# A change to a kernel

A Trainium2 kernel in Tile for eight cores. Each change is traced through the code before it is run; then its result is given, and at the end why.

## The reference

~~~python
import numpy as np
import jax
import jax.numpy as jnp
def _softmax(x, axis=-1):
    return jax.nn.softmax(x, axis=axis)
def _gelu(x):
    return jax.nn.gelu(x, approximate=True)
def _silu(x):
    return jax.nn.silu(x)
def _sigmoid(x):
    return jax.nn.sigmoid(x)
def _layernorm(x, axis=-1, eps=1e-05):
    m = jnp.mean(x, axis=axis, keepdims=True)
    v = jnp.var(x, axis=axis, keepdims=True)
    return (x - m) / jnp.sqrt(v + eps)
def _scatter_add(tgt, idx, src, axis=0):
    return tgt.at[idx].add(src)
def _segment_sum(src, seg, n):
    return jax.ops.segment_sum(src, seg, n)
kernel_name = 'mk_adj_resnorm_d2_adj_r2_43287d'
def setup_float32(seed: int=0):
    np.random.seed(seed)
    _w = jnp.asarray
    def _rec_inputs():
        import jax
        import jax.numpy as jnp
        _gk = jax.random.key(0)
        x = 7.22e-05 + 1 * jax.random.normal(jax.random.fold_in(_gk, 1), (64, 128, 256), jnp.float32)
        _a = jax.random.bernoulli(jax.random.fold_in(_gk, 2), 0.015625, (128, 128))
        _a = jnp.logical_or(_a, jnp.swapaxes(_a, -1, -2))
        _a = jnp.logical_or(_a, jnp.eye(128, dtype=bool))
        _af = _a.astype(jnp.float32)
        adj = _af
        return (x, adj)
    x, adj = _rec_inputs()
    def _L0_gnn_setup():
        import jax, jax.numpy as jnp
        import numpy as np
        B, N, D = (8, 1024, 256)
        key = jax.random.key(0)
        k1, k2, k3, k4, k5 = jax.random.split(key, 5)
        neuron_states = jax.random.normal(k1, (B, N, D), dtype=jnp.float32)
        adjacency = jax.random.randint(k2, (N, N), 0, 2).astype(jnp.float32)
        scale = 1.0 / np.sqrt(D)
        Wq = jax.random.normal(k3, (D, D), dtype=jnp.float32) * scale
        Wk = jax.random.normal(k4, (D, D), dtype=jnp.float32) * scale
        Wv = jax.random.normal(k5, (D, D), dtype=jnp.float32) * scale
        return {'neuron_states': neuron_states, 'adjacency': adjacency, 'Wq': Wq, 'Wk': Wk, 'Wv': Wv}
    _L0_gnn_all = _L0_gnn_setup()
    _L0_gnn_in = {k: v for k, v in _L0_gnn_all.items() if k in ('Wq', 'Wk', 'Wv')}
    del _L0_gnn_all
    def _L1_gnn_setup():
        import jax, jax.numpy as jnp
        import numpy as np
        B, N, D, H = (16, 1025, 256, 8)
        LN_EPS = 1e-05
        def _make_mask(key, n):
            n_proto = n - 1
            adj = jax.random.bernoulli(key, 0.03, (n_proto, n_proto)).astype(jnp.float32)
            adj = jnp.clip(adj + adj.T + jnp.eye(n_proto, dtype=jnp.float32), 0.0, 1.0)
            mask = jnp.zeros((n, n), dtype=jnp.float32)
            mask = mask.at[0, :].set(1.0).at[:, 0].set(1.0)
            mask = mask.at[1:, 1:].set(adj)
            return mask
        key = jax.random.key(0)
        ks = jax.random.split(key, 7)
        s = 1.0 / np.sqrt(D)
        return {'x': jax.random.normal(ks[0], (B, N, D), dtype=jnp.float32), 'w_qkv': jax.random.uniform(ks[1], (D, 3 * D), dtype=jnp.float32, minval=-s, maxval=s), 'w_proj': jax.random.uniform(ks[2], (D, D), dtype=jnp.float32, minval=-s, maxval=s), 'b_proj': jnp.zeros((D,), dtype=jnp.float32), 'ln_gamma': jnp.ones((D,), dtype=jnp.float32), 'ln_beta': jnp.zeros((D,), dtype=jnp.float32), 'attn_mask': _make_mask(ks[3], N)}
    _L1_gnn_all = _L1_gnn_setup()
    _L1_gnn_in = {k: v for k, v in _L1_gnn_all.items() if k in ('w_qkv', 'w_proj', 'b_proj', 'ln_gamma', 'ln_beta')}
    del _L1_gnn_all
    return {'x': x, 'adj': adj, 'L0_gnn_Wq': _L0_gnn_in['Wq'], 'L0_gnn_Wk': _L0_gnn_in['Wk'], 'L0_gnn_Wv': _L0_gnn_in['Wv'], 'L1_gnn_w_qkv': _L1_gnn_in['w_qkv'], 'L1_gnn_w_proj': _L1_gnn_in['w_proj'], 'L1_gnn_b_proj': _L1_gnn_in['b_proj'], 'L1_gnn_ln_gamma': _L1_gnn_in['ln_gamma'], 'L1_gnn_ln_beta': _L1_gnn_in['ln_beta']}
def reference_float32(x, adj, L0_gnn_Wq, L0_gnn_Wk, L0_gnn_Wv, L1_gnn_w_qkv, L1_gnn_w_proj, L1_gnn_b_proj, L1_gnn_ln_gamma, L1_gnn_ln_beta):
    import jax
    import jax.numpy as jnp
    def _L0_gnn_ref(neuron_states, adjacency, Wq, Wk, Wv):
        import jax, jax.numpy as jnp
        import numpy as np
        B, N, D = (8, 1024, 256)
        q = jnp.einsum('bnd,ed->bne', neuron_states, Wq)
        k = jnp.einsum('bnd,ed->bne', neuron_states, Wk)
        v = jnp.einsum('bnd,ed->bne', neuron_states, Wv)
        rel = jnp.einsum('bnd,bmd->bnm', q, k)
        rel = adjacency.T[None, :, :] * rel
        rel = rel / jnp.linalg.norm(rel, axis=2, keepdims=True)
        return jnp.einsum('bnm,bmd->bnd', rel, v)
    def _L1_gnn_ref(x, w_qkv, w_proj, b_proj, ln_gamma, ln_beta, attn_mask):
        import jax, jax.numpy as jnp
        import numpy as np
        B, N, D, H = (16, 1025, 256, 8)
        LN_EPS = 1e-05
        def _make_mask(key, n):
            n_proto = n - 1
            adj = jax.random.bernoulli(key, 0.03, (n_proto, n_proto)).astype(jnp.float32)
            adj = jnp.clip(adj + adj.T + jnp.eye(n_proto, dtype=jnp.float32), 0.0, 1.0)
            mask = jnp.zeros((n, n), dtype=jnp.float32)
            mask = mask.at[0, :].set(1.0).at[:, 0].set(1.0)
            mask = mask.at[1:, 1:].set(adj)
            return mask
        b, n, d = x.shape
        hd = d // H
        scale = hd ** (-0.5)
        qkv = (x @ w_qkv).reshape(b, n, 3, H, hd).transpose(2, 0, 3, 1, 4)
        q, k, v = (qkv[0], qkv[1], qkv[2])
        attn = jnp.einsum('bhnd,bhmd->bhnm', q, k) * scale
        attn = jnp.where(attn_mask[None, None] == 0, -jnp.inf, attn)
        attn = jax.nn.softmax(attn, axis=-1)
        o = jnp.einsum('bhnm,bhmd->bhnd', attn, v).transpose(0, 2, 1, 3).reshape(b, n, d)
        o = o @ w_proj + b_proj
        mu = jnp.mean(o, axis=-1, keepdims=True)
        var = jnp.mean(jnp.square(o - mu), axis=-1, keepdims=True)
        ln = (o - mu) * jax.lax.rsqrt(var + LN_EPS) * ln_gamma + ln_beta
        return o + ln
    x = _layernorm(x + _L0_gnn_ref(x, adj, L0_gnn_Wq, L0_gnn_Wk, L0_gnn_Wv), axis=-1)
    x = _layernorm(x + _L1_gnn_ref(x, L1_gnn_w_qkv, L1_gnn_w_proj, L1_gnn_b_proj, L1_gnn_ln_gamma, L1_gnn_ln_beta, adj), axis=-1)
    return x
_drawn_inputs = setup_float32
def setup_float32(seed=0):
    import zlib
    import numpy as np
    out = dict(_drawn_inputs(seed))
    spreads = {'L1_gnn_b_proj': (0.0, 0.1), 'L1_gnn_ln_gamma': (1.0, 0.2), 'L1_gnn_ln_beta': (0.0, 0.1)}
    factors = {}
    for name, (base, spread) in spreads.items():
        noise = np.random.default_rng([zlib.crc32(name.encode()), seed]).standard_normal(out[name].shape)
        drawn = base * np.exp(spread * noise) if base else spread * noise
        out[name] = jnp.asarray(drawn.astype(out[name].dtype))
    for name, factor in factors.items():
        out[name] = (out[name] * factor).astype(out[name].dtype)
    return out
def setup_inputs():
    return {k: jnp.asarray(v).astype(jnp.bfloat16) for k, v in setup_float32(0).items()}
def reference(**inputs):
    out = reference_float32(**{k: v.astype(jnp.float32) for k, v in inputs.items()})
    return jax.tree.map(lambda v: v.astype(jnp.bfloat16), out)
~~~

## The kernel

This version passes the check below. Parts that the changes do not touch are left out, as marked.

~~~python
import numpy as np
import ml_dtypes
from concourse import bass, libnrt, mybir
F32 = mybir.dt.float32
BF = mybir.dt.bfloat16
ALU = mybir.AluOpType
ACTF = mybir.ActivationFunctionType
NB = 8
NP = 4
D = 256
H = 8
HD = 32
EPS = 1e-5
NEG = -1e30
PE, ACT, DVE, POOL = "PE", "ACT", "DVE", "POOL"
LETTER = {"P": PE, "A": ACT, "D": DVE, "O": POOL}
COL = 0.5
SLACK = 0.15
OFFS = (0.0,3.0,6.0,9.0)
SHOW = True
POOLB = (2, 2, 2, 0)
SAFE = 3600.0 * HD / (D * D)
GOFF = 8.0
PLAN = """
xt1c2:-1410.97:A nc0:-1171.01:D e2_2:-1107.44:A r0:-1086.85:P ot1:-928.80:P grow:-910.88:P grt:-908.25:P v1c3:-836.19:A ve10:-763.57:O q3:-754.23:P
rm2:-748.89:D f1_2:-736.19:A em2_0:-720.60:D tt1_1:-696.32:D e3_0:-669.33:A e00_3:-666.81:A otc0:-657.87:D q2:-643.17:P vc2:-642.86:A pa1_1:-628.69:P
xt1c3:-626.14:D gat7:-625.17:O rm0:-621.03:D rsq0:-614.07:O xt0:-614.00:P ve21_3:-612.47:O otc2:-608.16:D y0_2:-602.70:D q0:-584.08:P gat6:-583.24:O
f0_0:-572.67:D rn2:-559.79:O n0:-556.87:P ctrc2:-550.69:A pj1:-518.80:P f0_2:-516.75:D e3_1:-515.04:A qc1:-508.40:A k2:-489.26:P xt1:-482.71:P
ve3:-475.24:O y0_0:-469.78:D e1_0:-468.05:A otc1:-453.07:D tt1_3:-448.80:D av1_2:-446.77:P ve20_3:-433.30:O ctr1:-431.41:P on0:-425.65:D
f1_3:-412.78:D rn3:-409.11:O pa1_0:-407.41:P o2:-401.62:P b20:-400.19:D rsq1:-387.77:A ve1:-385.77:O zc1:-383.25:A nm1:-379.53:D pa1_3:-356.60:P
av1_3:-344.18:P zc0:-341.59:A v0:-339.47:P vc0:-339.47:A b22:-333.45:D on2:-326.70:D av1_0:-326.18:P dg2:-323.97:D pj0_3:-299.40:P z2:-291.09:P
o0:-287.58:P v10:-276.62:P adjt:-264.52:P gat3:-253.88:O r1:-248.32:P v2:-247.07:P y1_0:-244.04:D ve21:-221.32:O nm1_3:-214.91:D e20_3:-211.53:A
pa0_0:-202.42:P dg0:-201.48:D e2_1:-189.24:A e2_0:-188.96:A tt0_2:-182.66:D em3_0:-181.07:O kc1:-175.32:D f1_1:-173.78:A cmat:-165.75:D q1:-165.24:P
ot2:-160.96:P gat4:-160.53:O ot1_3:-154.46:P em2_2:-150.75:O em2_1:-145.74:D e3_2:-144.85:A n3:-130.11:P z0:-124.50:P nm0:-121.08:D nc1:-118.28:D
sc0:-114.11:P y0_1:-113.45:D k1:-108.91:P adjc:-106.61:D otc0_3:-97.14:A e0_0:-93.99:A rsq3:-90.11:O ve20:-84.21:O zc3:-70.00:A tt0_1:-58.99:D
ot0:-51.18:P f1_0:-49.23:A sq1_2:-48.00:A e30_3:-39.79:A k3:-36.85:P xt1c0:-34.73:A xtc1:-32.48:A rn1:-25.23:O ctrc1:-22.20:A k0:-21.71:P xt2:-19.19:P
xt12:-18.82:P tt0_0:-13.13:D v1c1:-8.15:D r3:-8.04:P b20_3:11.82:D b21:13.52:D qc0:14.38:A ve10_3:15.21:O gat0:17.12:O wvt:18.33:P kc3:22.59:A
sq1_1:24.69:A nc3:73.65:D nc2:74.66:D qc2:91.01:D sq1_0:95.18:A e10_3:98.62:A av0_3:100.72:P e0_1:110.96:A v11:111.68:P rm3:114.90:D sq0_3:115.46:A
gat2:116.92:O ve0:141.35:O dg1:146.36:D e1_2:150.03:A nm0_3:152.48:D warm:155.57:P ve22:156.31:O bt:157.51:P safe:159.88:D o3:161.51:P btc:165.12:A
v1:166.80:P gat1:168.32:O pa0_3:175.59:P r2:195.72:P pj0:212.97:P sc1:217.53:P pj2:222.72:P xt13:226.82:P ve11_3:229.84:O xt3:232.03:P mb:232.52:D
e01_3:235.79:A ve12:236.92:O tt1_2:244.25:D pj1_3:248.04:P sq0_2:253.45:A tt1_0:254.17:D grm:266.88:D qc3:270.11:D e31_3:279.87:A vc3:282.16:A
av0_2:282.28:P zc2:286.34:A n1:302.33:P av1_1:312.52:P dg3:314.44:D z3:317.73:P xt1c1:318.35:A av0_0:319.13:P rm1:327.64:D em3_1:343.18:O
y1_1:344.48:D sc3:352.50:P ctrc0:356.71:A y0_3:357.10:D v1c2:361.05:A z1:368.61:P xt10:368.80:P pa0_1:377.39:P f0_3:381.02:A gat5:385.30:O
xtc0:386.06:D pa1_2:391.14:P v1c0:398.27:A ctr2:403.28:P rs:407.29:A sq0_0:429.63:A e0_2:440.02:A on1:448.84:D o1:456.17:P gram:477.15:P xtc2:479.81:D
otc1_3:488.11:A nm2:494.12:D y1_2:494.92:D v12:499.50:P y1_3:515.28:D wcc:518.95:D b21_3:520.78:D n2:521.49:P b3:525.81:D b1:526.65:D f0_1:531.92:A
kc2:535.55:A gabs:542.23:A ve11:543.66:O b2:559.20:D vc1:564.97:A tt0_3:566.47:D on1_3:586.01:D av0_1:662.34:P v13:671.96:P on0_3:703.82:D
e11_3:713.16:A ctr0:719.18:P ve2:726.28:O e1_1:766.51:A e21_3:809.55:A b0:812.06:D ot0_3:822.87:P v3:873.39:P em3_2:922.74:D wvtc:932.05:D
sq0_1:945.03:A kc0:955.56:A rsq2:959.50:A pa0_2:1002.08:P xt11:1033.01:P xtc3:1040.46:A rn0:1087.16:O sq1_3:1330.40:A sc2:1340.92:P
"""
SPLIT = (False, False, False, True)
def input_shard_spec():
    return {"x": (("core_a", "core_b", "hbm"), None, None)}
class Op:
    __slots__ = ("name", "engs", "fn", "deps", "alloc", "uses", "off", "idx", "tail", "prio")
class Sched:
    def __init__(self, latency, slack):
        self.ops, self.by, self.avail = [], {}, {}
        self.latency, self.slack = latency, slack
    def ready_at(self, name, t):
        self.avail[name] = t
    def op(self, name, engs, fn, deps=(), alloc=(), uses=(), off=0.0):
        o = Op()
        o.name, o.fn, o.deps, o.alloc, o.uses, o.off = name, fn, list(deps), list(alloc), list(uses), off
        o.engs = engs if isinstance(engs, list) else [engs]
        o.idx = len(self.ops)
        self.ops.append(o)
        assert name not in self.by, name
        self.by[name] = o
    def run(self):
        readers, after = {}, {}
# ... lines 71 to 75 left out
        def tail(o):
            if getattr(o, "tail", None) is None:
                o.tail = max([tail(a) for a in after.get(o.name, [])], default=0.0) + o.engs[0][1] + self.latency[o.engs[0][0]]
            return o.tail
        for o in self.ops:
            o.tail = None
        for o in self.ops:
            o.prio = o.off - tail(o)
        for w in PLAN.split():
            name, prio, eng = w.split(":")
            o = self.by[name]
            o.prio = float(prio)
            o.engs = [g for g in o.engs if g[0] == LETTER[eng]]
        fin, fin_eng = dict(self.avail), {}
        eng_t = {PE: 0.0, ACT: 0.0, DVE: 0.0, POOL: 0.0}
        banks = [(0.0, k) for k in range(8)]
        held, last = {}, {}
        pending = list(self.ops)
        order = []
        while pending:
            cands = []
            for o in pending:
                if any(d not in fin for d in o.deps) or len(banks) < len(o.alloc):
                    continue
                tb = max([b[0] for b in sorted(banks)[: len(o.alloc)]], default=0.0)
                best = None
                for eng, cost in o.engs:
                    t = max(eng_t[eng], tb)
                    for d in o.deps:
                        fe = fin_eng.get(d)
# ... lines 106 to 127 left out
        for t, end, eng, o, got in order:
# ... lines 129 to 150 left out
def kernel(tc, ins, outs):
# ... lines 152 to 158 left out
    ):
        x_sb = [cst.tile([128, 2, D], BF, name=f"x_sb{p}") for p in range(NP)]
        xv = ins["x"].rearrange("b n d -> n b d")
        cst_sb = cst.tile([128, 132], BF, name="cst_sb")
        ident, hind = cst_sb[:, 0:128], cst_sb[:, 128:132]
        wq = cst.tile([128, 2, D], BF, name="wq")
        wk_ = cst.tile([128, 2, D], BF, name="wk_")
        wv = cst.tile([128, 2, D], BF, name="wv")
        wqkv = cst.tile([128, 2, 3 * D], BF, name="wqkv")
        wpr = cst.tile([128, 2, D], BF, name="wpr")
        adj = cst.tile([128, 128], BF, name="adj_sb")
        gam = cst.tile([128, D], BF, name="gam")
        betar = cst.tile([128, D], BF, name="betar")
        brow = cst.tile([128, D], BF, name="brow")
# ... lines 173 to 182 left out
        nc.sync.dma_start(out=brow[:], in_=ins["L1_gnn_b_proj"][:].unsqueeze(0).broadcast_to([128, D]))
        nc.sync.dma_start(out=gam[:], in_=ins["L1_gnn_ln_gamma"][:].unsqueeze(0).broadcast_to([128, D]))
        nc.sync.dma_start(out=betar[:], in_=ins["L1_gnn_ln_beta"][:].unsqueeze(0).broadcast_to([128, D]))
        nc.sync.dma_start(out=x_sb[3][:], in_=xv[:, 6:8, :])
        neghalf = cst.tile([128, 2], F32, name="neghalf")
        avg = cst.tile([128, 128], BF, name="avg")
        ones_col = cst.tile([128, 1], BF, name="ones_col")
        warm = cst.tile([128, 512], BF, name="warm")
        nc.vector.memset(warm[:], 0.0)
        nc.vector.memset(neghalf[:], -0.5)
        nc.vector.memset(avg[:], 1.0 / 128)
        nc.vector.memset(ones_col[:], 1.0)
        navg = cst.tile([128, 128], BF, name="navg")
        nc.vector.memset(navg[:], -1.0 / D)
        cmat = cst.tile([128, 128], BF, name="cmat")
        v1 = [cst.tile([128, 2, H, 33], BF, name=f"v1_{p}") for p in range(NP)]
        for p in range(NP):
            nc.gpsimd.memset(v1[p][:, :, :, 32:33], 1.0)
        bt = cst.tile([128, 2, D], BF, name="bt")
        wvt = cst.tile([128, 2, D], BF, name="wvt")
        mb = cst.tile([128, 128], BF, name="mb")
        wcc = cst.tile([128, 2, D], BF, name="wcc")
        wc = cst.tile([128, 2, 3, D], BF, name="wc")
        bcc = cst.tile([128, 2, D], BF, name="bcc")
        rs = cst.tile([128, 2], F32, name="rs")
        rb = cst.tile([128, 1], F32, name="rb")
        jw = cst.tile([128, D], BF, name="jw")
        outc = [cst.tile([128, 2, D], BF, name=f"outc{p}") for p in range(NP)]
        lat = {PE: 0.2, ACT: 0.2, DVE: 0.15, POOL: 0.1, None: 0.0}
        S = Sched(lat, SLACK)
        for name, t in dict(wq=3.6, wk=4.0, x0=4.2, ident=4.4, x1=4.8, wv=5.1, adj=5.4, wqkv=6.9, x2=7.2, wpr=7.6, brow=7.8, gam=8.0, beta=8.2, x3=8.6).items():
            S.ready_at(name, t)
        P = {}
        tiles = {}
        def sb(name, shape, dt=BF):
            if name not in tiles:
                tiles[name] = cst.tile(shape, dt, name=name)
            return tiles[name]
        def f32b(b):
            return P[b]
        def copy(eng, o, i):
            if eng == ACT:
                nc.scalar.copy(o, i)
            else:
                nc.vector.tensor_copy(o, i)
        def cols(n, k=1):
            return n * COL / 1000 + 0.02 * k
        CP32 = [(ACT, 0.478), (DVE, 0.598)]
        CP16 = [(DVE, 0.331), (ACT, 0.478)]
        def f_warm(e):
            for _ in range(8):
                nc.tensor.matmul(P["w"][:], lhsT=warm[:, 0:128], rhs=warm[:], start=True, stop=True)
        S.op("warm", (PE, 4.0), f_warm, alloc=["w"])
        def f_bt(e):
            for dt_ in range(2):
                for t in range(2):
                    nc.tensor.matmul(P["bt"][:, dt_ * 256:(dt_ + 1) * 256], lhsT=wq[:, t, dt_ * 128:(dt_ + 1) * 128], rhs=wk_[:, t, :], start=(t == 0), stop=(t == 1))
        S.op("bt", (PE, cols(1024)), f_bt, deps=["wq", "wk"], alloc=["bt"])
        S.op("btc", (ACT, 0.478), lambda e: copy(e, bt[:].rearrange("p t d -> p (t d)"), P["bt"][:]), deps=["bt"], uses=["bt"])
        def f_wvt(e):
            pst = P["wvt"].bitcast16()
            for t in range(2):
                for dt_ in range(2):
                    nc.tensor.transpose(pst[:, dt_ * 256 + t * 128: dt_ * 256 + (t + 1) * 128], wv[:, t, dt_ * 128:(dt_ + 1) * 128], ident)
        S.op("wvt", (PE, cols(512)), f_wvt, deps=["wv", "ident"], alloc=["wvt"])
        S.op("wvtc", CP16, lambda e: copy(e, wvt[:].rearrange("p t d -> p (t d)"), P["wvt"].bitcast16()[:]), deps=["wvt"], uses=["wvt"])
        adjt = cst.tile([128, 128], BF, name="adjt")
        def f_adj(e):
            nc.tensor.transpose(P["adj"].bitcast16()[:, 0:128], adj[:], ident)
        S.op("adjt", (PE, cols(128)), f_adj, deps=["adj", "ident"], alloc=["adj"])
        S.op("mb", (DVE, 0.131), lambda e: nc.vector.tensor_scalar(mb[:], P["adj"].bitcast16()[:, 0:128], 0.0, NEG, op0=ALU.is_equal, op1=ALU.mult), deps=["adjt"], uses=["adj"])
        gabs = cst.tile([128, 4, 128], BF, name="gabs")
        growb = cst.tile([128, 2], BF, name="growb")
        gmax = cst.tile([1, 2], F32, name="gmax")
        gprod = cst.tile([1, 1], F32, name="gprod")
        safe = cst.tile([1, 1], mybir.dt.int32, name="safe")
        def f_gram(e):
            for w in range(2):
                for et in range(2):
                    for t in range(2):
                        blk = wqkv[:, t, w * D + et * 128: w * D + (et + 1) * 128]
                        nc.tensor.matmul(P["gram"][:, (w * 2 + et) * 128:(w * 2 + et + 1) * 128], lhsT=blk, rhs=blk, start=(t == 0), stop=(t == 1))
        def f_gabs(e):
            nc.scalar.activation(gabs[:].rearrange("p k c -> p (k c)"), P["gram"][:], ACTF.Abs)
        def f_grow(e):
            for k in range(4):
                nc.tensor.matmul(P["grow"][:, k * 4:(k + 1) * 4], lhsT=gabs[:, k, :], rhs=hind, start=True, stop=True)
        def f_grm(e):
            nc.vector.tensor_reduce(growb[:], P["grow"][:, 0:16].rearrange("p (w c) -> p w c", w=2), axis=mybir.AxisListType.X, op=ALU.max)
        def f_grt(e):
            for w in range(2):
                nc.tensor.matmul(P["grow"][0:1, 128 + w * 128:256 + w * 128], lhsT=growb[:, w:w + 1], rhs=ident, start=True, stop=True)
        def f_safe(e):
            nc.vector.tensor_reduce(gmax[:], P["grow"][0:1, 128:384].rearrange("p (w c) -> p w c", w=2), axis=mybir.AxisListType.X, op=ALU.max)
            nc.vector.tensor_tensor(gprod[:], gmax[:, 0:1], gmax[:, 1:2], op=ALU.mult)
            nc.vector.tensor_scalar(safe[:], gprod[:], SAFE, None, op0=ALU.is_le)
# ... lines 279 to 284 left out
        S.op("cmat", (DVE, 0.1), lambda e: nc.vector.tensor_scalar(cmat[:], ident, -1.0 / D, None, op0=ALU.add), deps=["ident"])
        S.op("adjc", (DVE, 0.131), lambda e: nc.vector.tensor_copy(adjt[:], P["adj"].bitcast16()[:, 0:128]), deps=["adjt"], uses=["adj"])
        def f_ctr(w):
            def f(e):
                for t in range(2):
                    for u in range(2):
                        nc.tensor.matmul(P[f"ctr{w}"][:, t * D:(t + 1) * D], lhsT=(cmat if u == t else navg)[:], rhs=wqkv[:, u, w * D:(w + 1) * D], start=(u == 0), stop=(u == 1))
            return f
        def f_rs(e):
            for t in range(2):
                nc.scalar.activation(jw[:], wpr[:, t, :], ACTF.Copy, scale=1.0 / D, accum_out=rs[:, t:t + 1])
            nc.scalar.activation(jw[:], brow[:], ACTF.Copy, scale=1.0 / D, accum_out=rb[:])
        def f_wcc(e):
            for t in range(2):
                nc.vector.tensor_scalar(wcc[:, t, :], wpr[:, t, :], rs[:, t:t + 1], None, op0=ALU.subtract)
            for i in range(2):
                nc.vector.tensor_scalar(bcc[:, i, :], brow[:], rb[:], None, op0=ALU.subtract)
        S.op("rs", (ACT, 1.2), f_rs, deps=["wpr", "brow"])
        S.op("wcc", (DVE, 0.8), f_wcc, deps=["rs"])
        for w in range(3):
            S.op(f"ctr{w}", (PE, cols(1024)), f_ctr(w), deps=["wqkv", "cmat"], alloc=[f"ctr{w}"])
            S.op(f"ctrc{w}", CP32, (lambda w: lambda e: copy(e, wc[:, :, w, :], P[f"ctr{w}"][:].rearrange("p (t d) -> p t d", t=2)))(w), deps=[f"ctr{w}"], uses=[f"ctr{w}"])
        def transposes(dst, src):
            for t in range(2):
                for i in range(2):
                    nc.tensor.transpose(dst[:, (t * 2 + i) * 128:(t * 2 + i + 1) * 128], src[:, i, t * 128:(t + 1) * 128], ident)
        keep = {}
        def pair(p):
            base = OFFS[p]
            split = SPLIT[p]
            n = lambda s: f"{s}{p}"
            def op(name, engs, fn, deps=(), alloc=(), uses=()):
                S.op(n(name), engs, fn, deps=[d[1:] if d[0] == "=" else n(d) for d in deps], alloc=[n(a) for a in alloc], uses=[n(u) for u in uses], off=base)
            keep[p] = {}
            xT = sb(n("xT"), [128, 2, 2, 128])
            zT = sb(n("zT"), [128, 2, 2, 128])
            v0 = sb(n("v0"), [128, 2, D])
            rT = sb(n("rT"), [128, 2, 128])
            rT2 = sb(n("rT2"), [128, 2, 128])
            nsq = sb(n("nsq"), [128, 2], F32)
            rn = sb(n("rn"), [128, 2], F32)
            y0 = sb(n("y0"), [128, 2, D])
            mv = sb(n("mv"), [128, 2, 2], F32)
            st = sb(n("st"), [128, 2, 6], F32)
            ve = sb(n("ve"), [128, 2], F32)
            r0 = sb(n("r0"), [128, 2], F32)
            dg = sb(n("dg"), [128, 2, 128])
# ... lines 332 to 337 left out
            oT = sb(n("oT"), [128, 2, 2, 128])
            ss = sb(n("ss"), [128, 2], F32)
            junk = sb(n("junk"), [128, 2, D])
            ve1 = sb(n("ve1"), [128, 2], F32)
            r1 = sb(n("r1"), [128, 2], F32)
            tt = sb(n("tt"), [128, 2, D])
            st2 = sb(n("st2"), [128, 2, 6], F32)
            mv2 = sb(n("mv2"), [128, 2, 2], F32)
            ve2 = sb(n("ve2"), [128, 2], F32)
            r2 = sb(n("r2"), [128, 2], F32)
# ... lines 348 to 350 left out
            PB = lambda k: P[n(k)]
            op("xt", (PE, cols(512)), lambda e: transposes(PB("bx").bitcast16(), x_sb[p]), deps=[f"=x{p}", "=ident"], alloc=["bx"])
            op("xtc", CP16, lambda e: copy(e, fl(xT), PB("bx").bitcast16()[:]), deps=["xt"], uses=["bx"])
            def f_z(e):
                pz = PB("bz")[:].rearrange("p (t c) -> p t c", t=2)
                for dt_ in range(2):
                    for t in range(2):
                        nc.tensor.matmul(pz[:, dt_, :], lhsT=bt[:, t, dt_ * 128:(dt_ + 1) * 128], rhs=xT[:, t, :, :].rearrange("p b n -> p (b n)"), start=(t == 0), stop=(t == 1))
            op("z", (PE, cols(1024)), f_z, deps=["xtc", "=btc"], alloc=["bz"])
            op("zc", CP32, lambda e: copy(e, fl(zT), PB("bz")[:]), deps=["z"], uses=["bz"])
            def f_v(e):
                pv = PB("bv")[:].rearrange("p (t c) -> p t c", t=2)
                for i in range(2):
                    for t in range(2):
                        nc.tensor.matmul(pv[:, i, :], lhsT=xT[:, t, i, :], rhs=wvt[:, t, :], start=(t == 0), stop=(t == 1))
            op("v", (PE, cols(1024)), f_v, deps=["xtc", "=wvtc"], alloc=["bv"])
            op("vc", CP32, lambda e: copy(e, v0[:].rearrange("p b d -> p (b d)"), PB("bv")[:]), deps=["v"], uses=["bv"])
            def f_r(e):
                for i in range(2):
                    for t in range(2):
                        nc.tensor.matmul(PB("br")[:, i * 128:(i + 1) * 128], lhsT=xT[:, t, i, :], rhs=zT[:, t, i, :], start=(t == 0), stop=(t == 1))
            op("r", (PE, cols(512)), f_r, deps=["zc"], alloc=["br"])
            def f_rsq(e):
                if e == ACT:
                    nc.scalar.activation(rT2[:], rT[:], ACTF.Square)
                else:
                    (nc.gpsimd if e == POOL else nc.vector).tensor_tensor(rT2[:], rT[:], rT[:], op=ALU.mult)
            op("rm", (DVE, 0.335), lambda e: nc.vector.tensor_tensor(rT[:], PB("br")[:, 0:256].rearrange("p (b n) -> p b n", b=2), adj[:].unsqueeze(1).broadcast_to([128, 2, 128]), op=ALU.mult), deps=["r", "=adj"], uses=["br"])
            op("rsq", [(POOL, 0.63), (DVE, 0.21), (ACT, 0.3)], lambda e: f_rsq(e), deps=["rm"])
            def f_n(e):
                for i in range(2):
                    nc.tensor.matmul(PB("br")[:, 256 + i:257 + i], lhsT=rT2[:, i, :], rhs=ones_col[:], start=True, stop=True)
# ... lines 383 to 385 left out
            def f_o(e):
                for i in range(2):
                    nc.tensor.matmul(PB("bo")[:, i * D:(i + 1) * D], lhsT=rT[:, i, :], rhs=v0[:, i, :], start=True, stop=True)
            op("o", (PE, cols(512)), f_o, deps=["rm", "vc"], alloc=["bo"])
            def f_y(i):
                return lambda e: nc.vector.scalar_tensor_tensor(y0[:, i, :], PB("bo")[:, i * D:(i + 1) * D], rn[:, i:i + 1], x_sb[p][:, i, :], op0=ALU.mult, op1=ALU.add)
            def f_b(e):
                for i in range(2):
                    nc.vector.bn_stats(st[:, i, :], y0[:, i, :])
                for i in range(2):
                    nc.vector.bn_aggr(mv[:, i, :], st[:, i, :])
                nc.vector.tensor_scalar(mv[:, :, 1], mv[:, :, 1], EPS, None, op0=ALU.add)
# ... lines 398 to 400 left out
            def f_ve(e):
                nc.gpsimd.tensor_tensor(r0[:], mv[:, :, 1], neghalf[:], op=ALU.pow)
            op("ve", (POOL, 0.67), f_ve, deps=["b"])
            def f_dg(e):
                for i in range(2):
                    nc.vector.tensor_scalar(dg[:, i, :], ident, r0[:, i:i + 1], None, op0=ALU.mult)
            op("dg", (DVE, 0.33), f_dg, deps=["ve"])
            def f_xt1(e):
                for t in range(2):
                    for i in range(2):
                        nc.tensor.matmul(PB("by")[:, (t * 2 + i) * 128:(t * 2 + i + 1) * 128], lhsT=y0[:, i, t * 128:(t + 1) * 128], rhs=dg[:, i, :], start=True, stop=True)
            op("xt1", (PE, cols(512)), f_xt1, deps=["dg"], alloc=["by"])
            op("xt1c", CP32, lambda e: copy(e, fl(x1T), PB("by")[:]), deps=["xt1"], uses=["by"])
            def f_qk(w, bank):
                def f(e):
                    pq = PB(bank)[:].rearrange("p (t c) -> p t c", t=2)
                    for et in range(2):
                        for t in range(2):
                            nc.tensor.matmul(pq[:, et, :], lhsT=wc[:, t, w, et * 128:(et + 1) * 128], rhs=x1T[:, t, :, :].rearrange("p b n -> p (b n)"), start=(t == 0), stop=(t == 1))
                return f
# ... lines 421 to 424 left out
            def f_v1(e):
                for i in range(2):
                    for t in range(2):
                        nc.tensor.matmul(PB("bv1")[:, i * D:(i + 1) * D], lhsT=x1T[:, t, i, :], rhs=wc[:, t, 2, :], start=(t == 0), stop=(t == 1))
            op("v1", (PE, cols(1024)), f_v1, deps=["xt1c", "=ctrc2"], alloc=["bv1"])
            op("v1c", CP32, lambda e: copy(e, v1[p][:, :, :, 0:32], PB("bv1")[:].rearrange("p (b h d) -> p b h d", b=2, h=H)), deps=["v1"], uses=["bv1"])
            def f_sc(e):
                for j in range(4 - POOLB[p]):
                    nc.tensor.matmul(PB(f"bs{j}_")[:].rearrange("p (c n) -> p c n", c=4), lhsT=ident, rhs=mb[:].unsqueeze(1).broadcast_to([128, 4, 128]), start=True, stop=False)
                for t in range(2):
                    for i in range(2):
                        for j in range(4):
                            c = (t * 2 + i) * 128
                            nc.tensor.matmul(PB(f"bs{j}_")[:, c:c + 128], lhsT=kT[32 * j:32 * j + 32, t, i, :], rhs=qT[32 * j:32 * j + 32, t, i, :], start=(j >= 4 - POOLB[p]), stop=(j >= 4 - POOLB[p] or (t == 1 and i == 1)))
            op("sc", (PE, cols(512 * (4 - POOLB[p])) + 0.4), f_sc, deps=["qc", "kc", "=mb"], alloc=[f"bs{j}_" for j in range(4)])
            def f_e(j, i):
                def f(e):
                    src = PB(f"bs{j}_")[:].rearrange("p (t b n) -> p t b n", t=2, b=2)
                    dst = pexp[j][:].rearrange("p (t b) n -> p t b n", t=2)
                    if i is None:
                        nc.scalar.activation(dst, src, ACTF.Exp, scale=HD ** -0.5)
                    else:
                        nc.scalar.activation(dst[:, :, i, :], src[:, :, i, :], ACTF.Exp, scale=HD ** -0.5)
                return f
# ... lines 449 to 457 left out
                    def f_em(e, j, i):
                        g = nc.gpsimd if e == POOL else nc.vector
                        if i is None:
                            g.tensor_tensor(pexp[j][:], pexp[j][:], adjt[:].unsqueeze(1).broadcast_to([128, 4, 128]), op=ALU.mult)
                        else:
                            v = pexp[j][:].rearrange("p (t b) n -> p t b n", t=2)[:, :, i, :]
                            g.tensor_tensor(v, v, adjt[:].unsqueeze(1).broadcast_to([128, 2, 128]), op=ALU.mult)
                    for i in halves:
                        op(f"em{j}{'' if i is None else i}_", [(POOL, 1.11), (DVE, 0.36)] if i is None else [(POOL, 0.6), (DVE, 0.22)], lambda e, j=j, i=i: f_em(e, j, i), deps=[f"e{j}{'' if i is None else i}_", "=adjc"])
            def f_av(i):
                def f(e):
                    for h in range(H):
                        nc.tensor.matmul(PB(f"ba{i}_")[:, h * 33:(h + 1) * 33], lhsT=pexp[h % 4][:, (h // 4) * 2 + i, :], rhs=v1[p][:, i, h, :], start=True, stop=True)
                return f
            def f_on(i):
                def f(e):
                    both = range(2) if i is None else [i]
                    pa = {b: PB(f"ba{b}_")[:, 0:264].rearrange("p (h c) -> p h c", h=H) for b in both}
                    for b in both:
                        nc.vector.reciprocal(rc[:, b, :].unsqueeze(2), pa[b][:, :, 32:33])
                    for b in both:
                        nc.vector.tensor_tensor(on[:, b, :, :], pa[b][:, :, 0:32], rc[:, b, :].unsqueeze(2).broadcast_to([128, H, 32]), op=ALU.mult)
                return f
# ... lines 481 to 491 left out
            for hi in halves:
                def f_ot(e, hi=hi):
                    for i in rng(hi):
                        for t in range(2):
                            c = (t * 2 + i) * 128
                            nc.tensor.transpose(PB("bot" + sfx(hi)).bitcast16()[:, c:c + 128], onf[:, i, t * 128:(t + 1) * 128], ident)
                def f_otc(e, hi=hi):
                    src = PB("bot" + sfx(hi)).bitcast16()[:].rearrange("p (t b n) -> p t b n", t=2, b=2)
                    copy(e, oT[:, :, sl(hi), :], src[:, :, sl(hi), :])
                op("ot" + sfx(hi), (PE, cols(512) * k_), f_ot, deps=["on"] if hi is None else [f"on{hi}_"], alloc=["bot" + sfx(hi)])
                op("otc" + sfx(hi), CP16 if hi is None else [(DVE, 0.2), (ACT, 0.264)], f_otc, deps=["ot" + sfx(hi)], uses=["bot" + sfx(hi)])
                def f_pj(e, hi=hi):
                    bk = PB("bp" + sfx(hi))
                    w0 = 0 if hi is None else hi * D
                    nc.tensor.matmul(bk[:, w0:w0 + (2 * D if hi is None else D)], lhsT=avg[:], rhs=bcc[:, sl(hi), :].rearrange("p b d -> p (b d)"), start=True, stop=False, skip_group_check=True)
                    for i in rng(hi):
                        for t in range(2):
                            nc.tensor.matmul(bk[:, i * D:(i + 1) * D], lhsT=oT[:, t, i, :], rhs=wcc[:, t, :], start=False, stop=(t == 1), skip_group_check=True)
                op("pj" + sfx(hi), (PE, cols(1536) * k_), f_pj, deps=["otc" + sfx(hi), "=wcc"], alloc=["bp" + sfx(hi)])
                def bpi(i, hi=hi):
                    return PB("bp" + sfx(hi))[:, i * D:(i + 1) * D]
                U = ["bp" + sfx(hi)]
                for i in rng(hi):
                    op(f"sq{i}_", (ACT, 0.357), lambda e, i=i, bpi=bpi: nc.scalar.activation(junk[:, i, :], bpi(i), ACTF.Square, accum_out=ss[:, i:i + 1]), deps=["pj" + sfx(hi)], uses=U)
                def f_ve1(e, hi=hi):
                    nc.gpsimd.tensor_scalar(ve1[:, sl(hi)], ss[:, sl(hi)], 1.0 / D, EPS, op0=ALU.mult, op1=ALU.add)
                    nc.gpsimd.tensor_tensor(r1[:, sl(hi)], ve1[:, sl(hi)], neghalf[:, sl(hi)], op=ALU.pow)
                PW = 0.93 if hi is None else 0.76
                op("ve1" + sfx(hi), (POOL, PW), f_ve1, deps=[f"sq{i}_" for i in rng(hi)])
                for i in rng(hi):
                    op(f"tt{i}_", (DVE, 0.396), lambda e, i=i, bpi=bpi: nc.vector.scalar_tensor_tensor(tt[:, i, :], bpi(i), r1[:, i:i + 1], gam[:], op0=ALU.mult, op1=ALU.mult), deps=["ve1" + sfx(hi), "=gam"], uses=U)
                    def f_pa(e, i=i, bpi=bpi):
                        nc.tensor.matmul(bpi(i), lhsT=dg[:, i, :], rhs=y0[:, i, :], start=False, stop=True, skip_group_check=True)
                        nc.tensor.matmul(bpi(i), lhsT=avg[:], rhs=betar[:], start=False, stop=True, skip_group_check=True)
                        nc.tensor.matmul(bpi(i), lhsT=ident, rhs=tt[:, i, :], start=False, stop=True, skip_group_check=True)
                    op(f"pa{i}_", (PE, cols(768)), f_pa, deps=[f"tt{i}_", "=beta"], uses=U)
                def f_b2(e, hi=hi, bpi=bpi):
                    for i in rng(hi):
                        nc.vector.bn_stats(st2[:, i, :], bpi(i))
                    for i in rng(hi):
                        nc.vector.bn_aggr(mv2[:, i, :], st2[:, i, :])
                    nc.vector.tensor_scalar(mv2[:, sl(hi), 1], mv2[:, sl(hi), 1], EPS, None, op0=ALU.add)
                op("b2" + sfx(hi), (DVE, 1.0 if hi is None else 0.65), f_b2, deps=[f"pa{i}_" for i in rng(hi)], uses=U)
                def f_ve2(e, hi=hi):
                    nc.gpsimd.tensor_tensor(r2[:, sl(hi)], mv2[:, sl(hi), 1], neghalf[:, sl(hi)], op=ALU.pow)
                op("ve2" + sfx(hi), (POOL, 0.67 if hi is None else 0.505), f_ve2, deps=["b2" + sfx(hi)])
                op("nm" + sfx(hi), (DVE, 0.07), lambda e, hi=hi: nc.vector.scalar_tensor_tensor(nm[:, sl(hi)], mv2[:, sl(hi), 0], -1.0, r2[:, sl(hi)], op0=ALU.mult, op1=ALU.mult), deps=["ve2" + sfx(hi)])
                def f_fin(e, i, bpi):
                    if e == ACT:
                        nc.scalar.activation(outc[p][:, i, :], bpi(i), ACTF.Identity, bias=nm[:, i:i + 1], scale=r2[:, i:i + 1])
                    else:
                        nc.vector.tensor_scalar(outc[p][:, i, :], bpi(i), mv2[:, i, 0:1], r2[:, i:i + 1], op0=ALU.subtract, op1=ALU.mult)
                for i in rng(hi):
                    op(f"f{i}_", [(ACT, 0.451), (DVE, 0.45)], lambda e, i=i, bpi=bpi: f_fin(e, i, bpi), deps=["nm" + sfx(hi)], uses=U)
        ov = out.rearrange("(r q) n d -> n r q d", r=8)
        coll, sent = {}, []
        chunks = [(p, i, i + 1) for p in range(NP) for i in range(2)]
        def f_gather(k):
            p, lo, hi = chunks[k]
            def f(e):
                cc = coll["cc"]
                sent.append(k)
                for arm in tc.SwitchCoreId([mybir.EngineType.Pool, mybir.EngineType.SP], n=256):
                    rank = arm.logical % 8
                    src = int(arm) % 128
                    dst = libnrt.logical_to_physical_core_id(arm.logical - rank, arm.node_id_4)
                    pa = libnrt.PhysicalAddress.from_phys(dst, node_id=arm.node_id_4)
                    if rank:
                        cc.remote_dma(ev[k][:, rank], outc[p][:, lo:hi, :], remote_sem=cc.sems[k], pid=pa.pnc, routing_id=pa.rid, dma_engine_mask=libnrt.get_dma_mask_from_physical(src, dst), local_sem=cc.sems[len(chunks)])
                        if len(sent) == len(chunks):
                            cc.wait_inc(cc.sems[len(chunks)], len(chunks) * libnrt.get_dma_mask_from_physical(src, dst).bit_count(), acquire_for_writing=[o_[:] for o_ in outc], block_collective=True)
                    else:
                        cc.wait_entry_barrier(synchronizes=[ev[k][:]])
                        inc = sum(libnrt.get_dma_mask_from_physical(libnrt.logical_to_physical_core_id(arm.logical + r, arm.node_id_4), src).bit_count() for r in range(1, 8))
                        cc.wait_inc(cc.sems[k], inc, acquire=[ev[k][:]])
                        nc.sync.dma_start(out=ov[:, 0, 2 * p + lo:2 * p + hi, :], in_=outc[p][:, lo:hi, :])
                        for i in range(lo, hi):
                            nc.sync.dma_start(out=ov[:, 1:8, 2 * p + i, :], in_=ev[k][:, 1:8, i - lo, :])
            return f
        for p in range(NP):
            pair(p)
        ev = [cst.tile([128, 8, hi - lo, D], BF, name=f"ev{k}") for k, (p, lo, hi) in enumerate(chunks)]
        for k, (p, lo, hi) in enumerate(chunks):
            S.op(f"gat{k}", (POOL, 0.4), f_gather(k), deps=[f"f{i}_{p}" for i in range(lo, hi)], off=OFFS[p])
        order = S.run()
        def f_fill(name, n):
            def f(e):
                for _ in range(n):
                    nc.tensor.matmul(P[name][:], lhsT=warm[:, 0:128], rhs=warm[:], start=True, stop=True)
            return f
        S.fill(order, f_fill, 0.26)
        class Bank:
            def __init__(self, tile):
                self.tile = tile
            def __getitem__(self, k):
                return self.tile[k]
            def bitcast16(self):
                return self.tile
        with tc.collective(replica_groups=[list(range(8))], shared_outs=[e[:] for e in ev], sems=len(chunks) + 1, alternate_barrier_sems=True) as cc, tc.manual_schedule():
            coll["cc"] = cc
            for t, end, eng, o, got in order:
                for b in o.alloc:
                    is16 = b.startswith(("bx", "bot", "wvt", "adj"))
                    P[b] = Bank(pp.tile([128, 512], BF if is16 else F32, tag=f"bank{got[b]}", name=f"ps_{b}"))
# ... lines 596 to 599 left out
        mbn = cst.tile([128, 128], BF, name="mbn")
        mx = cst.tile([128, 4], F32, name="mx")
        pn = cst.tile([128, 4, 128], BF, name="pn")
        evx = cst.tile([128, 8, NP * 2, D], BF, name="evx")
        outx = cst.tile([128, NP * 2, D], BF, name="outx")
        rv = nc.values_load(safe[:], min_val=0, max_val=1)
        with tc.If(rv < 1):
            def bank(k, dt=F32):
                return pp.tile([128, 512], dt, tag=f"bank{k}", name=f"fb{nc.next_id()}")
# ... lines 609 to 648 left out
~~~

## The check

Each version is built for the chip and then run in the instruction-level simulator with its race detector on. The run must end, and the outputs must be finite and agree with the reference within bounds. A version can fail by a data race, a semaphore race, a deadlock, NaN or inf, wrong values, a read of memory that it has not written, or a refusal by the build. The simulator fills memory that was never written with NaN and refuses most reads of bytes that still belong to an earlier tile. Tile gives a tile its slot at its first write; tiles of one tag take their slots in the order in which the code first writes them, while other ready work may be reordered; a deadlock over slots is found when the kernel is built.

## Change 1, to the kernel above

~~~diff
--- before.py
+++ after.py
@@ -13,7 +13,6 @@
 EPS = 1e-5
 NEG = -1e30
 PE, ACT, DVE, POOL = "PE", "ACT", "DVE", "POOL"
-LETTER = {"P": PE, "A": ACT, "D": DVE, "O": POOL}
 COL = 0.5
 SLACK = 0.15
 OFFS = (0.0,3.0,6.0,9.0)
@@ -21,32 +20,7 @@
 POOLB = (2, 2, 2, 0)
 SAFE = 3600.0 * HD / (D * D)
 GOFF = 8.0
-PLAN = """
-xt1c2:-1410.97:A nc0:-1171.01:D e2_2:-1107.44:A r0:-1086.85:P ot1:-928.80:P grow:-910.88:P grt:-908.25:P v1c3:-836.19:A ve10:-763.57:O q3:-754.23:P
-rm2:-748.89:D f1_2:-736.19:A em2_0:-720.60:D tt1_1:-696.32:D e3_0:-669.33:A e00_3:-666.81:A otc0:-657.87:D q2:-643.17:P vc2:-642.86:A pa1_1:-628.69:P
-xt1c3:-626.14:D gat7:-625.17:O rm0:-621.03:D rsq0:-614.07:O xt0:-614.00:P ve21_3:-612.47:O otc2:-608.16:D y0_2:-602.70:D q0:-584.08:P gat6:-583.24:O
-f0_0:-572.67:D rn2:-559.79:O n0:-556.87:P ctrc2:-550.69:A pj1:-518.80:P f0_2:-516.75:D e3_1:-515.04:A qc1:-508.40:A k2:-489.26:P xt1:-482.71:P
-ve3:-475.24:O y0_0:-469.78:D e1_0:-468.05:A otc1:-453.07:D tt1_3:-448.80:D av1_2:-446.77:P ve20_3:-433.30:O ctr1:-431.41:P on0:-425.65:D
-f1_3:-412.78:D rn3:-409.11:O pa1_0:-407.41:P o2:-401.62:P b20:-400.19:D rsq1:-387.77:A ve1:-385.77:O zc1:-383.25:A nm1:-379.53:D pa1_3:-356.60:P
-av1_3:-344.18:P zc0:-341.59:A v0:-339.47:P vc0:-339.47:A b22:-333.45:D on2:-326.70:D av1_0:-326.18:P dg2:-323.97:D pj0_3:-299.40:P z2:-291.09:P
-o0:-287.58:P v10:-276.62:P adjt:-264.52:P gat3:-253.88:O r1:-248.32:P v2:-247.07:P y1_0:-244.04:D ve21:-221.32:O nm1_3:-214.91:D e20_3:-211.53:A
-pa0_0:-202.42:P dg0:-201.48:D e2_1:-189.24:A e2_0:-188.96:A tt0_2:-182.66:D em3_0:-181.07:O kc1:-175.32:D f1_1:-173.78:A cmat:-165.75:D q1:-165.24:P
-ot2:-160.96:P gat4:-160.53:O ot1_3:-154.46:P em2_2:-150.75:O em2_1:-145.74:D e3_2:-144.85:A n3:-130.11:P z0:-124.50:P nm0:-121.08:D nc1:-118.28:D
-sc0:-114.11:P y0_1:-113.45:D k1:-108.91:P adjc:-106.61:D otc0_3:-97.14:A e0_0:-93.99:A rsq3:-90.11:O ve20:-84.21:O zc3:-70.00:A tt0_1:-58.99:D
-ot0:-51.18:P f1_0:-49.23:A sq1_2:-48.00:A e30_3:-39.79:A k3:-36.85:P xt1c0:-34.73:A xtc1:-32.48:A rn1:-25.23:O ctrc1:-22.20:A k0:-21.71:P xt2:-19.19:P
-xt12:-18.82:P tt0_0:-13.13:D v1c1:-8.15:D r3:-8.04:P b20_3:11.82:D b21:13.52:D qc0:14.38:A ve10_3:15.21:O gat0:17.12:O wvt:18.33:P kc3:22.59:A
-sq1_1:24.69:A nc3:73.65:D nc2:74.66:D qc2:91.01:D sq1_0:95.18:A e10_3:98.62:A av0_3:100.72:P e0_1:110.96:A v11:111.68:P rm3:114.90:D sq0_3:115.46:A
-gat2:116.92:O ve0:141.35:O dg1:146.36:D e1_2:150.03:A nm0_3:152.48:D warm:155.57:P ve22:156.31:O bt:157.51:P safe:159.88:D o3:161.51:P btc:165.12:A
-v1:166.80:P gat1:168.32:O pa0_3:175.59:P r2:195.72:P pj0:212.97:P sc1:217.53:P pj2:222.72:P xt13:226.82:P ve11_3:229.84:O xt3:232.03:P mb:232.52:D
-e01_3:235.79:A ve12:236.92:O tt1_2:244.25:D pj1_3:248.04:P sq0_2:253.45:A tt1_0:254.17:D grm:266.88:D qc3:270.11:D e31_3:279.87:A vc3:282.16:A
-av0_2:282.28:P zc2:286.34:A n1:302.33:P av1_1:312.52:P dg3:314.44:D z3:317.73:P xt1c1:318.35:A av0_0:319.13:P rm1:327.64:D em3_1:343.18:O
-y1_1:344.48:D sc3:352.50:P ctrc0:356.71:A y0_3:357.10:D v1c2:361.05:A z1:368.61:P xt10:368.80:P pa0_1:377.39:P f0_3:381.02:A gat5:385.30:O
-xtc0:386.06:D pa1_2:391.14:P v1c0:398.27:A ctr2:403.28:P rs:407.29:A sq0_0:429.63:A e0_2:440.02:A on1:448.84:D o1:456.17:P gram:477.15:P xtc2:479.81:D
-otc1_3:488.11:A nm2:494.12:D y1_2:494.92:D v12:499.50:P y1_3:515.28:D wcc:518.95:D b21_3:520.78:D n2:521.49:P b3:525.81:D b1:526.65:D f0_1:531.92:A
-kc2:535.55:A gabs:542.23:A ve11:543.66:O b2:559.20:D vc1:564.97:A tt0_3:566.47:D on1_3:586.01:D av0_1:662.34:P v13:671.96:P on0_3:703.82:D
-e11_3:713.16:A ctr0:719.18:P ve2:726.28:O e1_1:766.51:A e21_3:809.55:A b0:812.06:D ot0_3:822.87:P v3:873.39:P em3_2:922.74:D wvtc:932.05:D
-sq0_1:945.03:A kc0:955.56:A rsq2:959.50:A pa0_2:1002.08:P xt11:1033.01:P xtc3:1040.46:A rn0:1087.16:O sq1_3:1330.40:A sc2:1340.92:P
-"""
+ROOT = (False, False, False, True)
 SPLIT = (False, False, False, True)
 def input_shard_spec():
     return {"x": (("core_a", "core_b", "hbm"), None, None)}
@@ -81,11 +55,6 @@
             o.tail = None
         for o in self.ops:
             o.prio = o.off - tail(o)
-        for w in PLAN.split():
-            name, prio, eng = w.split(":")
-            o = self.by[name]
-            o.prio = float(prio)
-            o.engs = [g for g in o.engs if g[0] == LETTER[eng]]
         fin, fin_eng = dict(self.avail), {}
         eng_t = {PE: 0.0, ACT: 0.0, DVE: 0.0, POOL: 0.0}
         banks = [(0.0, k) for k in range(8)]
@@ -184,6 +153,9 @@
         nc.sync.dma_start(out=gam[:], in_=ins["L1_gnn_ln_gamma"][:].unsqueeze(0).broadcast_to([128, D]))
         nc.sync.dma_start(out=betar[:], in_=ins["L1_gnn_ln_beta"][:].unsqueeze(0).broadcast_to([128, D]))
         nc.sync.dma_start(out=x_sb[3][:], in_=xv[:, 6:8, :])
+        epsc = cst.tile([128, 1], F32, name="epsc")
+        dumm = cst.tile([1, 1], F32, name="dumm")
+        nc.vector.memset(epsc[:], EPS)
         neghalf = cst.tile([128, 2], F32, name="neghalf")
         avg = cst.tile([128, 128], BF, name="avg")
         ones_col = cst.tile([128, 1], BF, name="ones_col")
@@ -311,7 +283,7 @@
         keep = {}
         def pair(p):
             base = OFFS[p]
-            split = SPLIT[p]
+            split, root = SPLIT[p], ROOT[p]
             n = lambda s: f"{s}{p}"
             def op(name, engs, fn, deps=(), alloc=(), uses=()):
                 S.op(n(name), engs, fn, deps=[d[1:] if d[0] == "=" else n(d) for d in deps], alloc=[n(a) for a in alloc], uses=[n(u) for u in uses], off=base)
@@ -516,24 +488,53 @@
                 def f_ve1(e, hi=hi):
                     nc.gpsimd.tensor_scalar(ve1[:, sl(hi)], ss[:, sl(hi)], 1.0 / D, EPS, op0=ALU.mult, op1=ALU.add)
                     nc.gpsimd.tensor_tensor(r1[:, sl(hi)], ve1[:, sl(hi)], neghalf[:, sl(hi)], op=ALU.pow)
-                PW = 0.93 if hi is None else 0.76
-                op("ve1" + sfx(hi), (POOL, PW), f_ve1, deps=[f"sq{i}_" for i in rng(hi)])
+                def f_sd1(e, hi=hi):
+                    nc.scalar.activation(r1[:, sl(hi)], ss[:, sl(hi)], ACTF.Sqrt, bias=epsc[:], scale=1.0 / D)
+                if root:
+                    op("ve1" + sfx(hi), (ACT, 0.25), f_sd1, deps=[f"sq{i}_" for i in rng(hi)] + ["=tbl"])
+                else:
+                    op("ve1" + sfx(hi), (POOL, 0.93 if hi is None else 0.76), f_ve1, deps=[f"sq{i}_" for i in rng(hi)])
+                def rpi(i, hi=hi):
+                    return PB(f"bf{i}_")[:, 0:D] if root else bpi(i)
                 for i in rng(hi):
-                    op(f"tt{i}_", (DVE, 0.396), lambda e, i=i, bpi=bpi: nc.vector.scalar_tensor_tensor(tt[:, i, :], bpi(i), r1[:, i:i + 1], gam[:], op0=ALU.mult, op1=ALU.mult), deps=["ve1" + sfx(hi), "=gam"], uses=U)
-                    def f_pa(e, i=i, bpi=bpi):
-                        nc.tensor.matmul(bpi(i), lhsT=dg[:, i, :], rhs=y0[:, i, :], start=False, stop=True, skip_group_check=True)
-                        nc.tensor.matmul(bpi(i), lhsT=avg[:], rhs=betar[:], start=False, stop=True, skip_group_check=True)
-                        nc.tensor.matmul(bpi(i), lhsT=ident, rhs=tt[:, i, :], start=False, stop=True, skip_group_check=True)
-                    op(f"pa{i}_", (PE, cols(768)), f_pa, deps=[f"tt{i}_", "=beta"], uses=U)
-                def f_b2(e, hi=hi, bpi=bpi):
+                    def f_tt(e, i=i, bpi=bpi):
+                        if root:
+                            nc.vector.reciprocal(r1[:, i:i + 1], r1[:, i:i + 1])
+                        nc.vector.scalar_tensor_tensor(tt[:, i, :], bpi(i), r1[:, i:i + 1], gam[:], op0=ALU.mult, op1=ALU.mult)
+                    op(f"tt{i}_", (DVE, 0.52 if root else 0.396), f_tt, deps=["ve1" + sfx(hi), "=gam"], uses=U)
+                    def f_pr(e, i=i, rpi=rpi):
+                        nc.tensor.matmul(rpi(i), lhsT=dg[:, i, :], rhs=y0[:, i, :], start=root, stop=not root, skip_group_check=True)
+                        nc.tensor.matmul(rpi(i), lhsT=avg[:], rhs=betar[:], start=False, stop=not root, skip_group_check=True)
+                    def f_pa(e, i=i, rpi=rpi, f_pr=f_pr):
+                        if not root:
+                            f_pr(e)
+                        nc.tensor.matmul(rpi(i), lhsT=ident, rhs=tt[:, i, :], start=False, stop=True, skip_group_check=True)
+                    if root:
+                        op(f"pr{i}_", (PE, cols(512)), f_pr, deps=["dg", "=beta"], alloc=[f"bf{i}_"])
+                        op(f"pa{i}_", (PE, cols(256)), f_pa, deps=[f"tt{i}_", f"pr{i}_"], uses=[f"bf{i}_"])
+                    else:
+                        op(f"pa{i}_", (PE, cols(768)), f_pa, deps=[f"tt{i}_", "=beta"], uses=U)
+                V = [f"bf{i}_" for i in rng(hi)] if root else U
+                def f_b2(e, hi=hi, rpi=rpi):
                     for i in rng(hi):
-                        nc.vector.bn_stats(st2[:, i, :], bpi(i))
+                        nc.vector.bn_stats(st2[:, i, :], rpi(i))
                     for i in rng(hi):
                         nc.vector.bn_aggr(mv2[:, i, :], st2[:, i, :])
-                    nc.vector.tensor_scalar(mv2[:, sl(hi), 1], mv2[:, sl(hi), 1], EPS, None, op0=ALU.add)
-                op("b2" + sfx(hi), (DVE, 1.0 if hi is None else 0.65), f_b2, deps=[f"pa{i}_" for i in rng(hi)], uses=U)
+                    if not root:
+                        nc.vector.tensor_scalar(mv2[:, sl(hi), 1], mv2[:, sl(hi), 1], EPS, None, op0=ALU.add)
+                op("b2" + sfx(hi), (DVE, 1.0 if hi is None else (0.55 if root else 0.65)), f_b2, deps=[f"pa{i}_" for i in rng(hi)], uses=V)
                 def f_ve2(e, hi=hi):
                     nc.gpsimd.tensor_tensor(r2[:, sl(hi)], mv2[:, sl(hi), 1], neghalf[:, sl(hi)], op=ALU.pow)
+                def f_sd2(e, hi=hi):
+                    nc.scalar.activation(r2[:, sl(hi)], mv2[:, sl(hi), 1], ACTF.Sqrt, bias=epsc[:])
+                if root:
+                    op("ve2" + sfx(hi), (ACT, 0.25), f_sd2, deps=["b2" + sfx(hi)])
+                    for i in rng(hi):
+                        def f_fr(e, i=i, rpi=rpi):
+                            nc.vector.reciprocal(r2[:, i:i + 1], r2[:, i:i + 1])
+                            nc.vector.tensor_scalar(outc[p][:, i, :], rpi(i), mv2[:, i, 0:1], r2[:, i:i + 1], op0=ALU.subtract, op1=ALU.mult)
+                        op(f"f{i}_", (DVE, 0.57), f_fr, deps=["ve2" + sfx(hi)], uses=[f"bf{i}_"])
+                    continue
                 op("ve2" + sfx(hi), (POOL, 0.67 if hi is None else 0.505), f_ve2, deps=["b2" + sfx(hi)])
                 op("nm" + sfx(hi), (DVE, 0.07), lambda e, hi=hi: nc.vector.scalar_tensor_tensor(nm[:, sl(hi)], mv2[:, sl(hi), 0], -1.0, r2[:, sl(hi)], op0=ALU.mult, op1=ALU.mult), deps=["ve2" + sfx(hi)])
                 def f_fin(e, i, bpi):
@@ -568,6 +569,7 @@
                         for i in range(lo, hi):
                             nc.sync.dma_start(out=ov[:, 1:8, 2 * p + i, :], in_=ev[k][:, 1:8, i - lo, :])
             return f
+        S.op("tbl", (ACT, 1.35), lambda e: nc.scalar.activation(dumm[:], epsc[0:1, :], ACTF.Sqrt), deps=[f"e{j}{h}_{p}" for p in range(NP) for j in range(4) for h in (("0", "1") if SPLIT[p] else ("",))])
         for p in range(NP):
             pair(p)
         ev = [cst.tile([128, 8, hi - lo, D], BF, name=f"ev{k}") for k, (p, lo, hi) in enumerate(chunks)]
~~~

### Trace

1. The diff, hunk by hunk.
 - `LETTER` and the `PLAN` string go, and a tuple `ROOT = (False, False, False, True)` comes.
 - The loop in `run` that set `o.prio` and `o.engs` from the plan goes. Priorities become `o.off - tail(o)`, and ops with several engines keep all of them.
 - Two new SBUF tiles appear: `epsc` [128,1] F32, filled by `nc.vector.memset(epsc[:], EPS)`, and `dumm` [1,1] F32.
 - `pair` reads `root = ROOT[p]`.
 - In the projection tail, root pairs get ACT `Sqrt` plus DVE `reciprocal` in place of POOL `pow`, a new PSUM bank `bf{i}_` per half, a new op `pr{i}_`, shorter `pa{i}_`, and a new finish `f_fr` followed by `continue`.
 - A new op `tbl` on ACT depends on every exp op.

2. The plan removal. Do all ops still have an engine and a legal order? `o.engs` stays as given to `S.op`, for example `CP32 = [(ACT, 0.478), (DVE, 0.598)]`. The loop over `o.engs` computes a time per engine and takes candidates only when `all deps in fin`, which the visible test `any(d not in fin for d in o.deps)` states. Every body that has several engines branches on `e`: `copy`, `f_rsq`, `f_em`, `f_fin`. In `f_em`, `nc.gpsimd` handles `pexp`, which is multiplied in place by `adjt`; `f_rsq` on POOL handles `rT`. Neither operand is a PSUM bank. Closed for engine legality. The choice among candidates is in left-out lines and is not guessed at.

3. The new names. `tbl` has deps `e{j}{h}_{p}`. For p=0 that is `e0_0`..`e3_0`; for p=3, with SPLIT true, `e00_3`, `e01_3`, .., `e31_3`. The removed plan carried exactly such names (`e2_2`, `e00_3`, `e31_3`), so these ops exist. `"=tbl"` strips to `tbl`. The bank name `bf0_` becomes `bf0_3`, and `is16` tests `("bx", "bot", "wvt", "adj")`, so the tile is F32 [128,512]. `PB("bf0_")` gives `P["bf0_3"]`, the same key. `epsc` is written by the memset before any op is emitted, and `dumm` is only written. Closed.

4. Bank starvation. Can pair 3 wait on `tbl` while `tbl` waits for banks that pair 3 holds? Pair 3 can hold `bf0_3`, `bf1_3` (allocated by `pr`, which needs only `dg` and `beta`) and `bp0_3`, `bp1_3`. The `bp` banks need `otc`, hence pair 3's own exps, so at most `bf0_3`, `bf1_3` are held before pair 3's `sc3`. Its `alloc=[f"bs{j}_" for j in range(4)]` then needs four of the other six. Later pair 3 can hold four, leaving four, just enough for another pair's `sc`. The other pairs' banks are freed without `tbl`: their `ve1` is on POOL, since `root` is False. Their pre-score banks are copied out by ops that need no further bank. A waiting `bp` of pairs 0 to 2 finishes through `sq`, `ve1`, `tt`, `pa`, `b2`, `f`. So four become free eventually. No cycle shows.

5. The square roots. `f_sd1` for hi=0 writes `r1[:, 0:1]` = sqrt(ss/256 + 1e-5), with `ss` from `accum_out` in `sq0_`. `f_tt` then takes `nc.vector.reciprocal(r1[:, i:i + 1], ...)` in place, giving 1/sqrt. For the second norm, `f_b2` omits adding EPS and `f_sd2` supplies it by `bias=epsc[:]`; `f_fr` inverts `r2` and forms `(rpi - mean) * r2`. EPS is counted once in each. The Trainium skill (ScalarE page) says `Rsqrt` and `Reciprocal` on that engine have accuracy issues and recommends VectorE's reciprocal with a `Sqrt`; this is that pair in the other order. The ACT operands are F32 [128,1] columns in SBUF. Closed.

6. After `tbl`, ACT may run, among others, Square, copy, Identity and Sqrt. After `tbl`, ACT may run Square, copy, Identity and Sqrt. The skill says the compiler back end puts a load before every activation that needs one. A switch costs time and nothing else. Closed.

7. PSUM flags in `bf{i}_`. First matmul, `f_pr`: `lhsT=dg[:, i, :], rhs=y0[:, i, :], start=root`, True, into `[:, 0:256]`. Second: `avg` by `betar`, start False. Third, in `f_pa`: `ident` by `tt`, start False, stop True. The first clears the bank's bits and overwrites, and the next two add. `bf0_3` and `bf1_3` are separate banks, so neither clears the other. No read comes before `pa`: `b2` depends on `pa{i}_`. No unwritten bytes are read, since only columns 0 to 255 are touched. The accumulation itself is sound.

8. What sum does that bank hold? By hand for i=0 of pair 3: dg is diag(r0), so the first term is y0·r0, the first layer norm up to a per-row mean. The second is `avg` (1/128) over 128 equal rows, beta. The third is `tt` = bp·r1·gamma, the scaled layer norm. Total: x1 + beta + ln.

9. Compare with the old sum, which pairs 0 to 2 still use. There `rpi(i)` is `bpi(i)`, and the three matmuls have start False on top of the contents left by `f_pj`: `avg` by `bcc` plus `oT` by `wcc`. `wcc` is `wpr` minus its row mean and `bcc` is `brow` minus its mean, so these contents are o minus its row mean. Total: (o − mu) + x1 + beta + ln.

10. Does the reference need the o term? `return o + ln`, and then `_layernorm(x + ...)`: the sum is x + o + ln. A row mean drops out in the final norm; the centred o does not. So the root branch must carry o − mu into `bf`. Is there a writer? The writers of `bf{i}_` are `f_pr` (dg·y0, betar) and `f_pa` (tt). `tt` is `scalar_tensor_tensor(tt, bpi(i), r1, gam, mult, mult)`, with no plain copy of `bpi(i)`. `f_fr` reads only `rpi(i)`, `mv2` and `r2`. The bank `bp{hi}` is read by `sq` and `tt` alone. The o term is lost for pair 3.

11. Size of the loss. `w_qkv` and `w_proj` are uniform in ±1/16, standard deviation about 0.036; over 256 inputs of unit variance, v has about 0.58. Averaging over some five neighbours (edge probability about 0.03 over 128, plus self) gives about 0.26 or somewhat more, and the projection about 0.15; `b_proj` adds 0.1. So o − mu is around 0.2, beside x1 + ln of around 1.4. The final norm does not restore it: errors of about a tenth of the unit-scale output, several tenths at the extremes, fall on two of each core's eight graphs (batches 6 and 7). Bfloat16 rounding is far smaller than that.

12. Remaining places. `continue` skips only `nm` and `f_fin` for pair 3; its `f0_3`, `f1_3` are defined by `f_fr`, which the gathers `gat6`, `gat7` name in deps. `outc[3]` is written in both halves. No semaphore count changes. Closed.

13. Forecast. Scheduling and bank use show no fault in the printed lines, and everything stays finite. The certain fault on every schedule is the missing centred projection in pair 3's residual sum, so wrong values are expected. Doubt remains only over how wide the bounds are and over the left-out scheduling lines.

Verdict before the run: it gives wrong values (chance of passing: 6 in 100).

### Result

The version gave wrong values.

~~~text
AssertionError: relative error 4.479031e-02 > 2e-2
assert 0.0447903065701686 < 0.02
~~~

## Trying a fix

Step 10 found it: bank `bf{i}_` of pair 3 lacks the centred projection. The message's 4.479031e-02 against 2e-2 fits the loss sized in step 11, confined to batches 6 and 7. The repair adds `bpi(i)` in `f_tt`, which already holds that bank through `uses=U`.

~~~diff
--- before.py
+++ after.py
@@ -502,4 +502,6 @@
                             nc.vector.reciprocal(r1[:, i:i + 1], r1[:, i:i + 1])
                         nc.vector.scalar_tensor_tensor(tt[:, i, :], bpi(i), r1[:, i:i + 1], gam[:], op0=ALU.mult, op1=ALU.mult)
+                        if root:
+                            nc.vector.tensor_tensor(tt[:, i, :], bpi(i), tt[:, i, :], op=ALU.add)
                     op(f"tt{i}_", (DVE, 0.52 if root else 0.396), f_tt, deps=["ve1" + sfx(hi), "=gam"], uses=U)
                     def f_pr(e, i=i, rpi=rpi):
~~~

`tt` becomes o − mu plus the scaled norm, so the identity matmul completes x1 + beta + ln + o − mu in `bf{i}_`. The add has one PSUM input and follows the first write on the same engine, and the bank's uses, the deps and the costs given to the scheduler stay. The new cost is one more bfloat16 rounding of `tt`, small beside 2e-2. A second, smaller numeric fault hidden by the first is the main doubt. Chance of passing: 93 in 100.

The patched version passed the check.

The run confirms that putting o − mu into `tt` brings the outputs within the bounds; the patched version was not run on a chip. The patch cures the fault and keeps the whole change. It gives up a little precision, since o − mu is now rounded to bfloat16 inside `tt`, and it adds one DVE read of `bp` that the cost 0.52 does not count. Matmuls of `oT` by `wcc` into `bf{i}_`, with the bias part, are another place to mend.

## Why change 1 failed

The rule comes from the reference: the block returns `return o + ln`, so the last norm must receive x1 + o + ln.

Before the change `f_pa` added its terms with `start=False` to the bank where `f_pj` had left the centred o, so no line had to write o again. Pairs 0 to 2 keep this, because there `rpi(i)` is `bpi(i)`.

The values would be wrong on a chip too: the code leaves the term out on every schedule.

The trace in hindsight. The forecast was right. Steps 9 and 10 decided it. Step 12 is false in "skips only `nm` and `f_fin`": the `continue` also skips the POOL `op("ve2" ...)` with `f_ve2`, which root had already replaced by `f_sd2`; nothing follows from it.

Step 11 is a rough estimate. The result settles step 13's doubt over the bounds. Step 4 is too strong in "at most `bf0_3`, `bf1_3` are held before pair 3's `sc3`": pair 3's own pre-score banks, such as `bv1_3`, can be held then too, but they are copied out without `tbl`. Step 4 also rests partly on left-out scheduling lines; the run did reach the comparison of outputs, so no deadlock stopped this version. The patched version keeps the deps and banks of the failing one and passed, so the missing term was the only fault that the check saw.

To carry over. When a change moves a PSUM accumulation to another bank, list every term the old bank already held that the result needs, and find the line that still brings each into the sum.
